# Last group of the triangle product kept on chip: diagonal-tile matmuls and PE transposes replace the block-diagonal load and the DRAM round trip

A Trainium2 kernel in raw Bass, reviewed for correctness before it was run.

## The reference

~~~python
import numpy as np
import jax
import jax.numpy as jnp
def _softmax(x, axis=-1):
    return jax.nn.softmax(x, axis=axis)
def _gelu(x):
    return jax.nn.gelu(x, approximate=True)
def _silu(x):
    return jax.nn.silu(x)
def _sigmoid(x):
    return jax.nn.sigmoid(x)
def _layernorm(x, axis=-1, eps=1e-05):
    m = jnp.mean(x, axis=axis, keepdims=True)
    v = jnp.var(x, axis=axis, keepdims=True)
    return (x - m) / jnp.sqrt(v + eps)
def _scatter_add(tgt, idx, src, axis=0):
    return tgt.at[idx].add(src)
def _segment_sum(src, seg, n):
    return jax.ops.segment_sum(src, seg, n)
kernel_name = 'mk_conv_preact_d2_conv_nhwc128_r4_c935c3'
def setup_inputs(seed: int=0):
    np.random.seed(seed)
    _w = jnp.asarray
    def _rec_inputs():
        import jax
        import jax.numpy as jnp
        _gk = jax.random.key(seed)
        x = -0.000125 + 0.9999 * jax.random.normal(jax.random.fold_in(_gk, 1), (16, 32, 32, 32), jnp.float32)
        return x
    x = _rec_inputs()
    def _L0_conv_setup():
        import jax, jax.numpy as jnp
        import numpy as np
        N, L, D = (16, 32, 32)
        H, C = (8, 16)
        EPS = 1e-05
        key = jax.random.key(seed)
        ks = jax.random.split(key, 10)
        s = 0.02
        return {'z': jax.random.normal(ks[0], (N, L, L, D), dtype=jnp.float32), 'ln_w': jnp.ones((D,), jnp.float32), 'ln_b': jnp.zeros((D,), jnp.float32), 'Wq': jax.random.normal(ks[1], (D, H * C), jnp.float32) * s, 'Wk': jax.random.normal(ks[2], (D, H * C), jnp.float32) * s, 'Wv': jax.random.normal(ks[3], (D, H * C), jnp.float32) * s, 'Wg': jax.random.normal(ks[4], (D, H * C), jnp.float32) * s, 'bg': jnp.zeros((H * C,), jnp.float32), 'Wo': jax.random.normal(ks[5], (H * C, D), jnp.float32) * s, 'bo': jnp.zeros((D,), jnp.float32)}
    _L0_conv_all = _L0_conv_setup()
    _L0_conv_in = {k: v for k, v in _L0_conv_all.items() if k in ('ln_w', 'ln_b', 'Wq', 'Wk', 'Wv', 'Wg', 'bg', 'Wo', 'bo')}
    del _L0_conv_all
    def _L1_conv_setup():
        import jax, jax.numpy as jnp
        import numpy as np
        EPS = 1e-05
        AXIS = 1
        def _sparse_norm(x, alpha, beta):
            m = jnp.mean(x)
            v = jnp.var(x)
            nv = jax.lax.stop_gradient((x - m) * jax.lax.rsqrt(v + EPS))
            return alpha * nv + beta
        def _lin(x, W, b):
            return jnp.einsum('bijc,oc->bijo', x, W) + b
        key = jax.random.key(seed)
        ks = jax.random.split(key, 8)
        L, Cin, Cd = (128, 32, 32)
        g = 1.0 / np.sqrt(2.0)
        std_proj = g * np.sqrt(2.0 / (Cin + Cd))
        std_gate = np.sqrt(2.0 / (Cin + Cd))
        def w(k, o, i, s):
            return (jax.random.normal(k, (o, i), jnp.float32) * s).astype(jnp.float32)
        return {'z': jax.random.normal(ks[0], (1, L, L, Cin), jnp.float32), 'alpha_in': jnp.ones((1,), jnp.float32), 'beta_in': jnp.zeros((1,), jnp.float32), 'W_la': w(ks[1], Cd, Cin, std_proj), 'b_la': jnp.zeros((Cd,), jnp.float32), 'W_ga': w(ks[2], Cd, Cin, std_gate), 'b_ga': jnp.zeros((Cd,), jnp.float32), 'W_lb': w(ks[3], Cd, Cin, std_proj), 'b_lb': jnp.zeros((Cd,), jnp.float32), 'W_gb': w(ks[4], Cd, Cin, std_gate), 'b_gb': jnp.zeros((Cd,), jnp.float32), 'alpha_o': jnp.ones((1,), jnp.float32), 'beta_o': jnp.zeros((1,), jnp.float32), 'W_go': w(ks[5], Cin, Cin, std_gate), 'b_go': jnp.zeros((Cin,), jnp.float32), 'W_lo': w(ks[6], Cin, Cd, std_proj), 'b_lo': jnp.zeros((Cin,), jnp.float32)}
    _L1_conv_all = _L1_conv_setup()
    _L1_conv_in = {k: v for k, v in _L1_conv_all.items() if k in ('alpha_in', 'beta_in', 'W_la', 'b_la', 'W_ga', 'b_ga', 'W_lb', 'b_lb', 'W_gb', 'b_gb', 'alpha_o', 'beta_o', 'W_go', 'b_go', 'W_lo', 'b_lo')}
    del _L1_conv_all
    return {'x': x, 'L0_conv_ln_w': _L0_conv_in['ln_w'], 'L0_conv_ln_b': _L0_conv_in['ln_b'], 'L0_conv_Wq': _L0_conv_in['Wq'], 'L0_conv_Wk': _L0_conv_in['Wk'], 'L0_conv_Wv': _L0_conv_in['Wv'], 'L0_conv_Wg': _L0_conv_in['Wg'], 'L0_conv_bg': _L0_conv_in['bg'], 'L0_conv_Wo': _L0_conv_in['Wo'], 'L0_conv_bo': _L0_conv_in['bo'], 'L1_conv_alpha_in': _L1_conv_in['alpha_in'], 'L1_conv_beta_in': _L1_conv_in['beta_in'], 'L1_conv_W_la': _L1_conv_in['W_la'], 'L1_conv_b_la': _L1_conv_in['b_la'], 'L1_conv_W_ga': _L1_conv_in['W_ga'], 'L1_conv_b_ga': _L1_conv_in['b_ga'], 'L1_conv_W_lb': _L1_conv_in['W_lb'], 'L1_conv_b_lb': _L1_conv_in['b_lb'], 'L1_conv_W_gb': _L1_conv_in['W_gb'], 'L1_conv_b_gb': _L1_conv_in['b_gb'], 'L1_conv_alpha_o': _L1_conv_in['alpha_o'], 'L1_conv_beta_o': _L1_conv_in['beta_o'], 'L1_conv_W_go': _L1_conv_in['W_go'], 'L1_conv_b_go': _L1_conv_in['b_go'], 'L1_conv_W_lo': _L1_conv_in['W_lo'], 'L1_conv_b_lo': _L1_conv_in['b_lo']}
def reference(x, L0_conv_ln_w, L0_conv_ln_b, L0_conv_Wq, L0_conv_Wk, L0_conv_Wv, L0_conv_Wg, L0_conv_bg, L0_conv_Wo, L0_conv_bo, L1_conv_alpha_in, L1_conv_beta_in, L1_conv_W_la, L1_conv_b_la, L1_conv_W_ga, L1_conv_b_ga, L1_conv_W_lb, L1_conv_b_lb, L1_conv_W_gb, L1_conv_b_gb, L1_conv_alpha_o, L1_conv_beta_o, L1_conv_W_go, L1_conv_b_go, L1_conv_W_lo, L1_conv_b_lo):
    import jax
    import jax.numpy as jnp
    def _L0_conv_ref(z, ln_w, ln_b, Wq, Wk, Wv, Wg, bg, Wo, bo):
        import jax, jax.numpy as jnp
        import numpy as np
        N, L, D = (16, 32, 32)
        H, C = (8, 16)
        EPS = 1e-05
        n, l, _, d = z.shape
        mu = jnp.mean(z, axis=-1, keepdims=True)
        var = jnp.var(z, axis=-1, keepdims=True)
        zn = (z - mu) * jax.lax.rsqrt(var + EPS) * ln_w + ln_b
        q = (zn @ Wq).reshape(n, l, l, H, C)
        k = (zn @ Wk).reshape(n, l, l, H, C)
        v = (zn @ Wv).reshape(n, l, l, H, C)
        g = jax.nn.sigmoid(zn @ Wg + bg).reshape(n, l, l, H, C)
        att = jnp.einsum('iabhc,jabhc->ijabh', q, k) * (1.0 / np.sqrt(C))
        att = jax.nn.softmax(att, axis=1)
        o = jnp.einsum('ijabh,jabhc->iabhc', att, v) * g
        out = o.reshape(n, l, l, H * C) @ Wo + bo
        return out
    def _L1_conv_ref(z, alpha_in, beta_in, W_la, b_la, W_ga, b_ga, W_lb, b_lb, W_gb, b_gb, alpha_o, beta_o, W_go, b_go, W_lo, b_lo):
        import jax, jax.numpy as jnp
        import numpy as np
        EPS = 1e-05
        AXIS = 1
        def _sparse_norm(x, alpha, beta):
            m = jnp.mean(x)
            v = jnp.var(x)
            nv = jax.lax.stop_gradient((x - m) * jax.lax.rsqrt(v + EPS))
            return alpha * nv + beta
        def _lin(x, W, b):
            return jnp.einsum('bijc,oc->bijo', x, W) + b
        zn = _sparse_norm(z, alpha_in, beta_in)
        a = jax.nn.sigmoid(_lin(zn, W_ga, b_ga)) * _lin(zn, W_la, b_la)
        b = jax.nn.sigmoid(_lin(zn, W_gb, b_gb)) * _lin(zn, W_lb, b_lb)
        if AXIS == 1:
            k = jnp.einsum('bitc,bjtc->bijc', a, b)
        else:
            k = jnp.einsum('btic,btjc->bijc', a, b)
        kn = _sparse_norm(k, alpha_o, beta_o)
        return jax.nn.sigmoid(_lin(zn, W_go, b_go)) * _lin(kn, W_lo, b_lo)
    def _gn(v, G=32, eps=1e-05):
        B_, H_, W_, C_ = v.shape
        g = v.reshape(B_, H_, W_, G, C_ // G)
        m = jnp.mean(g, axis=(1, 2, 4), keepdims=True)
        s = jnp.var(g, axis=(1, 2, 4), keepdims=True)
        return ((g - m) / jnp.sqrt(s + eps)).reshape(v.shape)
    def _ln_c(v, eps=1e-06):
        m = jnp.mean(v, axis=-1, keepdims=True)
        s = jnp.var(v, axis=-1, keepdims=True)
        return (v - m) / jnp.sqrt(s + eps)
    def _ln_t(v, eps=1e-05):
        m = jnp.mean(v, axis=-1, keepdims=True)
        s = jnp.var(v, axis=-1, keepdims=True)
        return (v - m) / jnp.sqrt(s + eps)
    def _to_tokens(v):
        B_, H_, W_, C_ = v.shape
        return v.reshape(B_, H_ * W_, C_)
    def _from_tokens(t, like):
        return t.reshape(like.shape)
    x = x + _L0_conv_ref(_gn(x), L0_conv_ln_w, L0_conv_ln_b, L0_conv_Wq, L0_conv_Wk, L0_conv_Wv, L0_conv_Wg, L0_conv_bg, L0_conv_Wo, L0_conv_bo)
    x = x + _L1_conv_ref(_gn(x), L1_conv_alpha_in, L1_conv_beta_in, L1_conv_W_la, L1_conv_b_la, L1_conv_W_ga, L1_conv_b_ga, L1_conv_W_lb, L1_conv_b_lb, L1_conv_W_gb, L1_conv_b_gb, L1_conv_alpha_o, L1_conv_beta_o, L1_conv_W_go, L1_conv_b_go, L1_conv_W_lo, L1_conv_b_lo)
    return x
_drawn_inputs = setup_inputs
def setup_inputs(seed=0):
    import zlib
    import numpy as np
    out = dict(_drawn_inputs(seed))
    spreads = {'L0_conv_ln_w': (1.0, 0.6),
     'L0_conv_ln_b': (0.0, 0.8),
     'L0_conv_bg': (0.0, 0.8),
     'L0_conv_bo': (0.0, 0.1),
     'L1_conv_b_la': (0.0, 0.324),
     'L1_conv_b_ga': (0.0, 0.649),
     'L1_conv_b_lb': (0.0, 0.293),
     'L1_conv_b_gb': (0.0, 0.487),
     'L1_conv_b_go': (0.0, 0.471),
     'L1_conv_b_lo': (0.0, 0.3)}
    factors = {'L0_conv_Wq': 8.0,
     'L0_conv_Wk': 8.0,
     'L0_conv_Wv': 8.0,
     'L0_conv_Wg': 8.0,
     'L0_conv_Wo': 8.0}
    for name, (base, spread) in spreads.items():
        noise = np.random.default_rng([zlib.crc32(name.encode()), seed]).standard_normal(out[name].shape)
        drawn = base * np.exp(spread * noise) if base else spread * noise
        out[name] = jnp.asarray(drawn.astype(out[name].dtype))
    for name, factor in factors.items():
        out[name] = (out[name] * factor).astype(out[name].dtype)
    return out
~~~

## The kernel before

This version passed the check below.

Parts that the change does not touch are left out, as marked.

~~~python
import concourse.bass as bass
from concourse import mybir
from contextlib import ExitStack
f32 = mybir.dt.float32
f16 = mybir.dt.float16
bf16 = mybir.dt.bfloat16
ACT = mybir.ActivationFunctionType
ALU = mybir.AluOpType
AX = mybir.AxisListType
N, L, D, H, C = 16, 32, 32, 8, 16
A2, A4 = 4, 8
SB = 4
NS = L // SB
QS = SB * A4
COLS = QS * N
HP = H // 2
EPS = 1e-5
HI, LO = 0, 1
def build(nc, x, ln_w, ln_b, Wq, Wk, Wv, Wg, bg, Wo, bo, al_in, be_in, W_la, b_la, W_ga, b_ga,
          W_lb, b_lb, W_gb, b_gb, al_o, be_o, W_go, b_go, W_lo, b_lo, out):
    ctx = ExitStack()
    with ctx:
        def sb(name, shape, dt=f32):
            return ctx.enter_context(nc.sbuf_tensor(name, shape, dt))
        sem_names = {}
        def sem(name):
            s = ctx.enter_context(nc.semaphore(name))
# ... lines 28 to 37 left out
        Z = sb("Z", [128, 2, A4, 2, A2, D, SB], f16)
        t_sb = sb("t_sb", [128, 2, QS, H, N], f16)
        S_sb = sb("S_sb", [128, QS, A2, N])
        PP = sb("PP", [128, 2, QS, 128], f16)
        P2 = PP[:, 0].rearrange("p q (k m) -> p q k m", k=2)
        PT = PP[:, 1]
# ... lines 44 to 48 left out
        nmax = sb("nmax", [128, 2, 32])
        ident = sb("ident", [128, 128])
        ident16 = sb("ident16", [128, 128], f16)
        seqsum = sb("seqsum", [128, 128])
# ... lines 53 to 101 left out
        (Bgo, Blo, Ain, Bin, Aout, Bout, V, RV, KR, KS, KT, CV, T0, BGH, RW, BOH, BLH) = range(17)
        gn_sq = th[:, :, :, :].rearrange("p k h c -> p (k h c)").rearrange("p (e m) -> p e m", e=A2)
        gn_x = [S_sb[:, 16 * k:16 * k + 16].rearrange("p q a n -> p (q a n)") for k in (0, 1)]
        z1 = [t_sb[:, k].rearrange("p q h i -> p (q h i)").rearrange("p (a n b) -> p a n b", a=A4, n=N)
              for k in (HI, LO)]
        z1f = [v.rearrange("p (f n b) -> p f n b", f=A4, n=4)
               for v in (zc[:, :, :, :, :].rearrange("p k a b d -> p (k a b d)"), sq[:, :])]
        a_buf = [u_sb[:, 2 * k:2 * k + 2].rearrange("p h q i -> p (h q i)")
                 .rearrange("p (c i) -> p c i", c=D) for k in (0, 1)]
        b_buf = [u_sb[:, 4 + 2 * k:6 + 2 * k].rearrange("p h q i -> p (h q i)")
                 .rearrange("p (c i) -> p c i", c=D) for k in (0, 1)]
        x_perm = u_sb[:, :, :, :].rearrange("p h q i -> p (h q i)").rearrange("p (b e d) -> p b e d", b=L, e=A2)
        bbd = [PP[:, :, :, :].rearrange("p k q m -> p (k q m)").bitcast(f32)
               .rearrange("p (n c j) -> p n c j", n=4, j=L), x_tok[:, :, :, :].rearrange("p a b c -> p (a b c)").rearrange("p (n c j) -> p n c j", n=4, j=L)]
        gt = [S_sb[:, 4 * k:4 * k + 4].rearrange("p q a n -> p (q a n)")
              .rearrange("p (m c a) -> p m (c a)", a=A2, m=2) for k in range(3)]
        x1_nfb = xT[:, :].rearrange("p (b f n) -> p b n f", f=A4, n=N)
        k_sb = og[:, :, :].rearrange("p h c -> p (h c)")
        kT = th[:, :, :, :].rearrange("p k h c -> p (k h c)")
        tg = Z[:, :, :, :, :, :, :].rearrange("p r f k e d b -> p (r f k e d b)").bitcast(f32)
        x2 = tg[:, 4096:8192]
        tg = tg[:, 0:4096]
        pair_n = lambda v, u: v[:, :, 2 * u:2 * u + 2]
        unit4 = lambda v, u: pair_n(v.rearrange("p (b n f) -> p b n f", n=N, f=A4), u)
        unit = lambda v, u: unit4(v, u).rearrange("p b n f -> p b (n f)")
        unit_ps = lambda bank: bank[:, :].rearrange("p (f n b) -> p b n f", f=A4, n=2)
        kT_u = lambda u: kT.rearrange("p (f m) -> p f m", f=A4)[:, :, 64 * u:64 * u + 64]
        z1_u = lambda p, u: z1[p][:, :, 2 * u:2 * u + 2].rearrange("p f n b -> p f (n b)")
        bank_lo = lambda u: PS[(7, 0, 3, 4, 5, 6, 7, 0)[UNITS.index(u)]]
        out_tok = u_sb[:, :, :, :].rearrange("p h q i -> p (h q i)").rearrange("p (a b d) -> p a b d", a=A2, b=L)
        zn_dram = nc.dram_tensor("zn_dram", [N, A4, NS, 2, A2, D * SB], f16, kind="Internal").ap()
        k_dram = nc.dram_tensor("k_dram", [D, A4, A2, N * L], f32, kind="Internal").ap()
        PS = [ctx.enter_context(nc.psum_tensor(f"PS{i}", [128, 512], f32)) for i in range(8)]
        bank_tg = lambda i: PS[i % 3]
        bank_s = lambda i: PS[3 + i % 2]
        bank_b = lambda i: PS[5 + i % 2]
        bank_u = lambda i: PS[(5, 3, 4, 6)[i % 4]]
# ... lines 139 to 191 left out
        w_mm = sem("w_mm")
        x1_ok = sem("x1_ok")
        x1_sq = sem("x1_sq")
        x1_st = sem("x1_st")
        g2_ok = sem("g2_ok")
        g2_mm = sem("g2_mm")
        bbd_z = sem("bbd_z")
        z1_m = [sem("z1_m0"), sem("z1_m1")]
        z1_h = sem("z1_h")
        z1_l = [sem("z1_l0"), sem("z1_l1")]
        pj_mm = sem("pj_mm")
        pj_th = sem("pj_th")
        pj_ok = sem("pj_ok")
        bbd_ld = [sem("bbd_ld0"), sem("bbd_ld1")]
        k_mm = sem("k_mm")
        k_cp = sem("k_cp")
        k_sq = sem("k_sq")
        k_st = [sem("k_st0"), sem("k_st1")]
        kT_ld = [sem(f"kT_ld{g}") for g in range(4)]
        go_mm = sem("go_mm")
        go_th = sem("go_th")
        k_ok = sem("k_ok")
        ks_mm = sem("ks_mm")
        lo_mm = sem("lo_mm")
        lo_s = sem("lo_s")
        lo_g = sem("lo_g")
        x2_ok = [sem("x2_ok0"), sem("x2_ok1")]
        x2_mm = sem("x2_mm")
        x2_cp = [sem("x2_cp0"), sem("x2_cp1")]
        out_st = sem("out_st")
        LZ, LV = 7, 4
        LOOPS = (NS - 4) // 2
        UNITS = (0, 2, 4, 1, 3, 5, 6, 7)
        POOL_UNITS = (0, 2, 1, 3)
        NZ_MASKS, NZ_Z = 15, 3
        WTS, WTS2 = 16 * 9, 16 * 16
        def bcast(ap, axis, n):
            v = ap.unsqueeze(axis)
            return v.to_broadcast([n if i == axis else s for i, s in enumerate(v.shape)])
        edb = lambda z: z.rearrange("p e b d -> p e d b")
        def wait_zn(engine, j):
            if j == 0:
                engine.wait_ge(ln_0, LZ)
            else:
                engine.wait_ge(ln_z, LZ * j)
        block = ctx.enter_context(nc.Block())
        x_src = x.rearrange("n (f e) b c -> (n f) e (b c)", e=A2)
        out_dst = out.rearrange("n (f e) b c -> (n f) e (b c)", e=A2)
        def sp_store(sp, j, par):
            wait_zn(sp, j)
            sp.dma_start(zn_dram.rearrange("n f s k e m -> (n f) s (k e m)")[:, bass.ds(j, 1)],
                         zn_tok[:, par].rearrange("p k e d b -> p (k e d b)").unsqueeze(1)).then_inc(zn_st[par], 16)
        def sp_period(sp, j, par, half, last=False):
            sp.wait_ge(zT_ok, j + 1)
            if j == 1:
                sp.wait_ge(s_mm, 4)
            for e in range(A2):
                rows = slice(D * e, D * e + D)
                sp.dma_start(zbd[rows, e], znT[rows]).then_inc(zbd_ld, 16)
            if not last:
                sp_store(sp, j + 1, 1 - par)
            else:
                sp.wait_ge(u_mm, 8 * (j - 1))
            sp.wait_ge(zn_st[par], 16 * (half + 1))
            for copy in range(2):
                for e in range(A2):
                    r0 = 64 * copy + N * e
                    sp.dma_start(Z[r0:r0 + N, par, :, :, e].rearrange("p f k d b -> p f k (d b)"),
                                 zn_dram[:, :, bass.ds(j, 1), :, e].rearrange("n f s k m -> n (f s) k m")
                                 ).then_inc(Z_ld[par], 16)
        def k_store(engine, g):
            engine.wait_ge(k_cp, 2 * g + 2)
            src = k_sb.rearrange("p (s c m) -> p s c m", s=2, c=8)[:, g % 2]
            dst = k_dram[:, :, :, 128 * g:128 * g + 128]
            engine.dma_start(dst.rearrange("(c8 c4) f e m -> c4 (f e) c8 m", c4=4)
                             .rearrange("c4 i c8 m -> (c4 i) c8 m"), src).then_inc(k_st[g % 2], 16)
        def k_load(engine, g):
            engine.wait_ge(k_st[g % 2], 16 * (g // 2 + 1))
            for e in range(A2):
                engine.dma_start(kT.rearrange("p (f m) -> p f m", f=A4)[D * e:D * e + D, :, 128 * g:128 * g + 128],
                                 k_dram[:, :, e, 128 * g:128 * g + 128]).then_inc(kT_ld[g], 16)
        @block.sync
        def _(sp):
# ... lines 275 to 302 left out
            for it in range(LOOPS):
                for i in range(2):
                    sp_period(sp, 2 * it + 3 + i, 1 - i, it + 1 + i)
            sp_period(sp, NS - 1, 1, NS // 2 - 1, last=True)
            def bbd_load(g):
                sp.wait_ge(pj_ok, 16 * (g + 1))
                if g == 0:
                    sp.wait_ge(bbd_z, 2)
                if g >= 2:
                    sp.wait_ge(k_mm, 2 * (g - 1))
                for n in range(4):
                    rows = slice(L * n, L * n + L)
                    sp.dma_start(bbd[g % 2][rows, n].rearrange("p c j -> p (c j)"),
                                 b_buf[g % 2][rows].rearrange("p c j -> p (c j)")).then_inc(bbd_ld[g % 2], 16)
            bbd_load(0)
            bbd_load(1)
            k_store(sp, 0)
            k_load(sp, 0)
            bbd_load(2)
            k_store(sp, 1)
            k_load(sp, 1)
            bbd_load(3)
            k_store(sp, 2)
            k_load(sp, 2)
            k_store(sp, 3)
            k_load(sp, 3)
            for i in range(0, NS, 2):
                for m in (i, i + 1):
                    sp.wait_ge(x2_cp[m % 2], m // 2 + 1)
                sp.dma_start(out_dst[:, :, SB * D * i:SB * D * (i + 2)],
                             out_tok[:, :, SB * i:SB * (i + 2)].rearrange("p e b d -> p e (b d)")).then_inc(out_st, 16)
            sp.wait_ge(out_st, 16 * (NS // 2))
        def pool_ln_front(pool, j, par):
            z = zc[:, par].rearrange("p e b d -> p e (b d)").rearrange("p e (b d) -> p e b d", d=D)
            if j >= 2:
                wait_zn(pool, j - 2)
            nc.gpsimd.tensor_tensor(z, x_tok[:, :, bass.ds(j * SB, SB), :],
                                    bcast(bcast(gn_r[:, :], 1, SB), 1, A2), ALU.mult).then_inc(ln_z, 1)
            pool.wait_ge(ln_z, LZ * (j - 1) + 1)
            zf = zc[:, par].rearrange("p e b d -> p (e b) d")
            nc.gpsimd.tensor_tensor(zf, zf, bcast(gn_sh[:, :], 1, A2 * SB), ALU.add).then_inc(ln_z, 1)
        def pool_ln_back(pool, j, par):
            zf = zc[:, par].rearrange("p e b d -> p (e b) d")
            pool.wait_ge(ln_v, LV * (j + 1))
# ... lines 347 to 356 left out
        def pool_norm(pool, m, ks):
            pool.wait_ge(p_rec, 2 * m + ks[0] // 2 + 1)
            for k in ks:
                P = S_sb[:, 8 * k:8 * k + 8].rearrange("p q a n -> p (q a) n")
                nc.gpsimd.tensor_tensor(P, P, bcast(rden[:, 32 * k:32 * k + 32], 2, N), ALU.mult).then_inc(p_nrm, 1)
        def p_low(engine, ops, m, ks):
            for k in ks:
                P = S_sb[:, 8 * k:8 * k + 8].rearrange("p q a n -> p q (a n)")
# ... lines 365 to 393 left out
        def z1_low(engine, ops, g, done):
            halves = 2 if g == 0 else 1
            for k in range(halves):
                fs = slice(A4 // halves * k, A4 // halves * (k + 1))
                engine.wait_ge(z1_h, g + k + 1 + (g > 0))
                ops.tensor_tensor(z1[LO][:, fs, 4 * g:4 * g + 4], z1f[g % 2][:, fs], z1[HI][:, fs, 4 * g:4 * g + 4],
# ... lines 400 to 411 left out
        def _(pool):
            nc.gpsimd.memset(minus_half[:, :], -0.5).then_inc(zeros_z, 1)
            seq = seqsum[:, :].rearrange("p (n f) -> p n f", f=A4)
            chn = chsum[:, :].rearrange("p (e c) -> p e c", c=D)
            nc.gpsimd.memset(ident[:, :], 0.0).then_inc(zeros_z, 1)
            nc.gpsimd.memset(seqsum[:, :], 1.0 / (L * L)).then_inc(zeros_z, 1)
            nc.gpsimd.memset(headmask[:, :], 1.0).then_inc(zeros_z, 1)
            nc.gpsimd.memset(chsum[:, :], 0.0).then_inc(zeros_z, 1)
            pool.wait_ge(zeros_z, 5)
            nc.gpsimd.affine_select(out=ident[:, :], in_=ident[:, :], compare_op=ALU.not_equal, fill=1.0, base=0,
                                    pattern=[[-1, 128]], channel_multiplier=1).then_inc(zeros_z, 1)
            nc.gpsimd.affine_select(out=seq, in_=seq, compare_op=ALU.is_ge, fill=0.0, base=0,
# ... lines 424 to 431 left out
            for k in range(A2):
                if k:
                    pool.wait_ge(zeros_z, 10 + k)
                nc.gpsimd.affine_select(out=chn, in_=chn, compare_op=ALU.not_equal, fill=1.0 / (L * L), base=-D * k,
                                        pattern=[[0, A2], [-1, D]], channel_multiplier=1).then_inc(zeros_z, 1)
            nc.gpsimd.tensor_copy(ident16[:, :], ident[:, :]).then_inc(zeros_z, 1)
            chunk = lambda e: x_tok[:, e].rearrange("p b d -> p (b d)")
            for k in range(2):
# ... lines 440 to 484 left out
        def act_znT(act, j):
# ... lines 486 to 489 left out
            dst = znT[:, :, :].rearrange("p k c -> p (k c)").rearrange("p (k f n) -> p k f n", f=A4, n=N)
            nc.scalar.copy(dst, src).then_inc(zT_ok, 1)
        def act_weights(act):
            for r in range(2):
# ... lines 494 to 498 left out
        def act_period(act, j, par, half, tail=True, B=True, A=True, LN=True):
# ... lines 500 to 567 left out
            if tail:
                p_high((0, 1, 2) if A else range(4))
            if A:
                t_high(range(3, H))
# ... lines 572 to 583 left out
        def _(act):
# ... lines 585 to 606 left out
            for g in range(A2):
                rows = slice(D * g, D * g + D)
                nc.scalar.mul(A_bd[rows, HI, :, g], PS[1][rows, 0:256].rearrange("p (h d) -> p h d", h=H),
                              0.25).then_inc(wprep_a, 1)
            act.wait_ge(wts_in, WTS)
# ... lines 612 to 633 left out
            def z1_high(g):
                if g == 0:
                    act.wait_ge(z1_m[0], 4)
                else:
                    act.wait_ge(z1_m[1], 4 * g)
                halves = 2 if g == 0 else 1
                for k in range(halves):
                    fs = slice(A4 // halves * k, A4 // halves * (k + 1))
                    nc.scalar.copy(z1[HI][:, fs, 4 * g:4 * g + 4], z1f[g % 2][:, fs]).then_inc(z1_h, 1)
            z1_high(0)
            def gates(g):
                for f in range(A4):
                    if A4 * g + f in (2, 6, 13):
                        z1_high((2, 6, 13).index(A4 * g + f) + 1)
                    i = A4 * g + f
                    act.wait_ge(pj_mm, i + 1)
                    if i >= 3:
                        act.wait_ge(pj_ok, 2 * (i - 2))
                    nc.scalar.activation(gt[i % 3].rearrange("p m x -> p (m x)"), PS[i % 3][:, 0:256],
                                         ACT.Tanh, scale=0.5).then_inc(pj_th, 1)
            def k_copies(g):
                if g == 0:
                    act.wait_ge(z1_l[1], 2)
                for h in range(2):
                    i = 2 * g + h
                    act.wait_ge(k_mm, i + 1)
                    if g >= 2:
                        act.wait_ge(k_st[g % 2], 16)
                    dst = k_sb.rearrange("p (s c m) -> p s c m", s=2, c=8)[:, g % 2, 4 * h:4 * h + 4]
                    nc.scalar.activation(dst.rearrange("p c m -> p (c m)"), PS[3 + i % 4][:, :], ACT.Identity,
                                         accum_out=ksum[:, 0, i:i + 1]).then_inc(k_cp, 1)
                    nc.scalar.activation(sq[:, 512 * h:512 * h + 512], PS[3 + i % 4][:, :], ACT.Square,
                                         accum_out=ksum[:, 1, i:i + 1]).then_inc(k_sq, 1)
            gates(0)
            gates(1)
            k_copies(0)
            gates(2)
            k_copies(1)
            gates(3)
            k_copies(2)
            act.wait_ge(g2_ok, 9)
            def out_gates(js):
                for j in js:
                    act.wait_ge(go_mm, j + 1)
                    nc.scalar.activation(unit4(tg, j), unit_ps(PS[j % 3]), ACT.Tanh,
                                         bias=col[:, BGH:BGH + 1], scale=0.5).then_inc(go_th, 1)
            out_gates(range(0, 6))
            k_copies(3)
            out_gates((6, 7))
            act.wait_ge(k_ok, 8)
            for u in UNITS:
                act.wait_ge(lo_mm, UNITS.index(u) + 1)
                nc.scalar.activation(unit4(x2, u), unit_ps(bank_lo(u)), ACT.Identity, bias=col[:, CV:CV + 1], scale=col[:, KS:KS + 1]).then_inc(lo_s, 1)
            for i in range(0, NS, 2):
                act.wait_ge(x2_mm, i + 1)
                nc.scalar.copy(out_tok[:, :, SB * i:SB * i + SB].rearrange("p e b d -> p b e d"),
                               PS[1 + i % 3][:, :].rearrange("p (b e d) -> p b e d", b=SB, e=A2)).then_inc(x2_cp[0], 1)
        def dve_ln_centre(dve, j, par):
            z = zc[:, par].rearrange("p e b d -> p (e b) d")
            if j == 0:
                dve.wait_ge(ln_0, 2)
            else:
                dve.wait_ge(ln_z, LZ * (j - 1) + 2)
            nc.vector.tensor_reduce(ln_mu[:, par], z, op=ALU.add, axis=AX.X).then_inc(ln_v, 1)
            dve.wait_ge(ln_v, LV * j + 1)
            nc.vector.scalar_tensor_tensor(out=z, in0=bcast(ln_mu[:, par], 2, D), scalar=-1.0 / D, in1=z,
                                           op0=ALU.mult, op1=ALU.add).then_inc(ln_v, 1)
# ... lines 701 to 729 left out
        def dve_period(dve, j, par, tail=True, B=True, A=True, LN=True, stats=True):
# ... lines 731 to 749 left out
            def gate_o(ks):
                for k in ks:
                    dve.wait_ge(o_mm, HP * s + k + 1)
                    dve.wait_ge(g_th, HP * s + k + 1)
                    nc.vector.scalar_tensor_tensor(out=og[:, k], in0=th[:, par, k], scalar=1.0, in1=bank_o(k)[:, :],
                                                   op0=ALU.add, op1=ALU.mult).then_inc(o_ok, 1)
            for h in range(H if A else 0):
                if h == 3 and B:
                    gate_o(range(A2))
# ... lines 759 to 772 left out
            for k in range(4 if A else 0):
                S = bank_s(k)[:, :].rearrange("p (r n) -> p r n", n=N)
# ... lines 775 to 792 left out
        def dve_weights2(dve):
            dve.wait_ge(zeros_w2, 1)
            dve.wait_ge(wprep_a, 9)
            for g in range(A2):
                rows = slice(D * g, D * g + D)
                for kind in range(2):
                    nc.vector.tensor_copy(W1_bd[rows, HI, kind, :, :, g].rearrange("p m d -> p (m d)"),
                                          w12_f[rows, 64 * kind:64 * kind + 64]).then_inc(wprep2, 1)
                nc.vector.tensor_copy(Wgo_bd[rows, HI, g], w12_f[rows, 128:160]).then_inc(wprep2, 1)
                nc.vector.tensor_copy(Wlo_bd[rows, g], w12_f[rows, 160:192]).then_inc(wprep2, 1)
            dve.wait_ge(wprep2, 16)
            for g in range(A2):
# ... lines 805 to 834 left out
        def _(dve):
# ... lines 836 to 889 left out
            for g in range(A2):
                rows = slice(D * g, D * g + D)
                nc.vector.scalar_tensor_tensor(out=A_bd[rows, LO, :, g], in0=PS[1][rows, 0:256]
                                               .rearrange("p (h d) -> p h d", h=H), scalar=0.25,
                                               in1=A_bd[rows, HI, :, g], op0=ALU.mult,
                                               op1=ALU.subtract).then_inc(wprep, 1)
            dve_ln_centre(dve, 1, 1)
# ... lines 897 to 940 left out
            for i in range(4 * A4):
                g, f = divmod(i, A4)
                if f == 0 and g >= 2:
                    dve.wait_ge(k_mm, 2 * (g - 1))
                    dve.wait_ge(bbd_ld[g % 2], 64 * (g // 2))
                dve.wait_ge(pj_th, i + 1)
                lin = PS[i % 3][:, 256:512].rearrange("p (m c a) -> p m c a", a=A2, m=2)
                for m, dst in ((0, a_buf), (1, b_buf)):
                    nc.vector.scalar_tensor_tensor(out=dst[g % 2][:, :, A2 * f:A2 * f + A2],
                                                   in0=gt[i % 3][:, m].rearrange("p (c a) -> p c a", a=A2),
                                                   scalar=1.0, in1=lin[:, m], op0=ALU.add,
                                                   op1=ALU.mult).then_inc(pj_ok, 1)
                if i == 2:
                    z1_low(dve, nc.vector, 1, z1_l[0])
            def kstep(n, ins):
                ins.then_inc(k_ok, 1)
                dve.wait_ge(k_ok, n)
            dve.wait_ge(k_cp, 8)
            dve.wait_ge(k_sq, 8)
            kstep(1, nc.vector.tensor_reduce(ksum2[:, :], ksum[:, :, :], op=ALU.add, axis=AX.X))
            dve.wait_ge(ks_mm, 1)
            kstep(2, nc.vector.tensor_copy(g2[:, 0, 0:2], PS[7][:, 0:2]))
            kstep(3, nc.vector.scalar_tensor_tensor(out=col[:, V:V + 1], in0=g2[:, 0, 0:1], scalar=g2[:, 0, 0:1],
                                                    in1=g2[:, 0, 1:2], op0=ALU.mult, op1=ALU.subtract))
            kstep(4, nc.vector.tensor_scalar(col[:, RV:RV + 1], col[:, V:V + 1], -1.0, EPS, ALU.mult, ALU.add))
            kstep(5, nc.vector.tensor_scalar(col[:, T0:T0 + 1], g2[:, 0, 0:1], -1.0, None, ALU.mult))
            dve.wait_ge(rsq_k, 1)
            kstep(6, nc.vector.tensor_scalar(col[:, KS:KS + 1], col[:, KR:KR + 1], col[:, Aout:Aout + 1], 0.5,
                                             ALU.mult, ALU.mult))
            dve.wait_ge(g2_ok, 18)
            kstep(7, nc.vector.tensor_scalar(col[:, KT:KT + 1], col[:, KS:KS + 1], col[:, T0:T0 + 1],
                                             col[:, BOH:BOH + 1], ALU.mult, ALU.add))
            kstep(8, nc.vector.tensor_scalar(col[:, CV:CV + 1], col[:, KT:KT + 1], col[:, RW:RW + 1],
                                             col[:, BLH:BLH + 1], ALU.mult, ALU.add))
            dve.wait_ge(go_th, 8)
            for i, u in enumerate(UNITS):
                dve.wait_ge(lo_s, i + 1)
                nc.vector.scalar_tensor_tensor(out=unit(x2, u), in0=unit(tg, u), scalar=1.0, in1=unit(x2, u),
                                               op0=ALU.add, op1=ALU.mult).then_inc(lo_g, 1)
                if u not in POOL_UNITS:
                    dve.wait_ge(lo_g, i + 1)
                    nc.vector.tensor_tensor(unit4(x2, u), unit4(x2, u), pair_n(x1_nfb, u), ALU.add).then_inc(x2_ok[1], 1)
            for i in range(1, NS, 2):
                dve.wait_ge(x2_mm, i + 1)
                nc.vector.tensor_copy(out_tok[:, :, SB * i:SB * i + SB].rearrange("p e b d -> p b e d"),
                                      PS[1 + i % 3][:, :].rearrange("p (b e d) -> p b e d", b=SB, e=A2)
                                      ).then_inc(x2_cp[1], 1)
        def mm(o, l, r, start=True, stop=True):
            return nc.tensor.matmul(o, l, r, start=start, stop=stop)
        def split_mm(o, wt, mv):
            mm(o, wt[HI], mv[HI], True, False)
            mm(o, wt[LO], mv[HI], False, False)
            return mm(o, wt[HI], mv[LO], False, True)
        def pe_znT(pe, j, par):
            wait_zn(pe, j)
# ... lines 996 to 999 left out
            for k in (HI, LO):
                for b in range(SB):
                    at = 128 * (SB * k + b)
                    last = nc.tensor.transpose(zt[:, at:at + 128], tok[:, k, :, b], ident16[:, :])
            last.then_inc(zT_mm, 1)
        def pe_t(pe, j, hs=range(H)):
            if hs[0] == 0:
# ... lines 1007 to 1014 left out
        def pe_gate(pe, j, ks):
            for k in ks:
                if k < 3:
                    pe.wait_ge(t_lo, H * j + H - 2 + k)
                else:
                    pe.wait_ge(g_th, HP * j + 1)
            for n, (w, z) in enumerate(((HI, HI), (LO, HI), (HI, LO))):
                for k in ks:
                    rows = slice(D * k, D * k + D)
                    last = mm(bank_tg(H + k)[:, :], Wg_s[rows, w], znT[rows, z], n == 0, n == 2)
                    if n == 2:
                        last.then_inc(g_mm, 1)
        def pe_scores(pe, j, ks):
            if ks[0] == 0:
# ... lines 1029 to 1032 left out
            for k in ks:
# ... lines 1034 to 1037 left out
                for q in range(8 * k, 8 * k + 8):
                    last = split_mm(bank_s(k)[:, 64 * (q % 8):64 * (q % 8) + 64],
                                    [t_sb[:, p, q].rearrange("p h i -> p (h i)") for p in (HI, LO)],
                                    [zbd[:, :, p, N * q:N * q + N] for p in (HI, LO)])
                last.then_inc(s_mm, 1)
        def pe_PT(pe, s, ks):
            if ks[0] == 0 and s >= 1:
                pe.wait_ge(o_ok, HP * s)
            for k in ks:
# ... lines 1047 to 1049 left out
                for q in range(8 * k, 8 * k + 8):
                    last = nc.tensor.transpose(bank_b(k)[:, :].bitcast(f16)[:, 128 * (q % 8):128 * (q % 8) + 128],
                                               P2[:, q].rearrange("p k m -> p (k m)"), ident16[:, :])
                last.then_inc(pt_mm, 1)
        def pe_u(pe, s, par, half):
            pe.wait_ge(Z_ld[par], 128 * (half + 1))
            for k in range(8):
# ... lines 1057 to 1060 left out
                for q in range(4 * k, 4 * k + 4):
                    b, f = divmod(q, A4)
                    o = bank_u(k)[:, 128 * (q % 4):128 * (q % 4) + 128]
                    Zq = Z[:, par, f].rearrange("p k e d b -> p k (e d) b")[:, :, :, b]
                    mm(o, Zq[:, HI], PT[:, q], True, False)
                    last = mm(o, Zq[:, LO], PT[:, q], False, True)
                last.then_inc(u_mm, 1)
        def pe_o(pe, s):
            pe.wait_ge(u_ok, 8 * (s + 1))
            for r in range(2):
                for c in range(HP):
                    for k in range(A2):
                        rows = slice(D * k, D * k + D)
                        last = mm(bank_o(k)[32 * c:32 * c + 32],
                                  Wv_p[rows, 2 * c + r].rearrange("p r c -> p (r c)"),
                                  u_sb[rows, 2 * c + r].rearrange("p q i -> p (q i)"), r == 0, r == 1)
                        if r == 1 and c == HP - 1:
                            last.then_inc(o_mm, 1)
        def pe_out(pe, s):
            for k in range(A2):
                pe.wait_ge(o_ok, HP * s + k + 1)
                last = mm(bank_w[D * k:D * k + D], Wo_h[:, :], og[:, k])
            last.then_inc(w_mm, 1)
        def pe_period(pe, j, par, half, B=True, A=True):
            s = j - 2
# ... lines 1086 to 1115 left out
            pe_out(pe, s)
        @block.tensor
        def _(pe):
            pe.wait_ge(wts_in, WTS)
            pe.wait_ge(zeros_z, NZ_MASKS)
            for k in range(2):
                last = nc.tensor.transpose(PS[4][:, D * k:D * k + D], wq_in[:, k], ident[0:D, 0:D])
            last.then_inc(wT_mm, 1)
            pe.wait_ge(gn_ok, 4)
            mm(PS[0][:, 0:2 * D], seqsum[:, :], gn_sum[:, :, :].rearrange("p k d -> p (k d)")).then_inc(gn_mm, 1)
            pe.wait_ge(xp_ok, A2)
            for i in range(NS):
                if i >= 2:
                    pe.wait_ge(xT_ok, i - 1)
                for b in range(SB):
                    last = nc.tensor.transpose(PS[2 + i % 2][:, 128 * b:128 * b + 128],
                                               x_perm[:, SB * i + b].rearrange("p e d -> p (e d)"), ident[:, :])
                last.then_inc(xT_mm, 1)
                if i == 5:
                    pe_znT(pe, 0, 0)
                if i == 4:
                    pe.wait_ge(wprep, 3)
                    for h in range(H):
                        last = mm(PS[1][:, D * h:D * h + D], wqTm[:, h], wkT[:, :])
                    last.then_inc(wT_mm, 1)
            pe.wait_ge(wts2_in, WTS2)
            nc.tensor.transpose(PS[6][:, 0:128], w1_in[:, :, :].rearrange("p g d -> p (g d)"),
                                ident[:, :]).then_inc(wT_mm, 1)
            nc.tensor.transpose(PS[6][:, 128:192], w2_in[:, :, :].rearrange("p g d -> p (g d)"),
                                ident[0:64, 0:64]).then_inc(wT_mm, 1)
            pe.wait_ge(xT_ok, NS)
            pe.wait_ge(wprep, 7)
# ... lines 1148 to 1155 left out
            pe.wait_ge(g2_ok, 1)
            mm(PS[0][:, 0:2 * N], chsum[:, :], g2[:, 0:2].rearrange("p k n -> p (k n)")).then_inc(g2_mm, 1)
            pe.wait_ge(g2_ok, 8)
            mm(PS[1][:, 0:1], allsum[:, 0], col[:, V:V + 1]).then_inc(g2_mm, 1)
            mm(PS[2][:, 0:1], Wlo_bd[:, :, :].rearrange("p e d -> p (e d)"), ones_col[:, :]).then_inc(g2_mm, 1)
            pe.wait_ge(g2_ok, 10)
            def project(g):
                for f in range(A4):
# ... lines 1164 to 1167 left out
                    if i >= 3:
                        pe.wait_ge(pj_ok, 2 * (i - 2))
                    o = PS[i % 3][:, :]
                    zz = [z1[p][:, f, 4 * g:4 * g + 4].rearrange("p n b -> p (n b)") for p in (HI, LO)]
                    W = [W1_bd[:, p].rearrange("p k m d e -> p (k m d e)") for p in (HI, LO)]
                    mm(o, ones_bf[:, :], B1[:, :, :, :, :].rearrange("p k m d e -> p (k m d e)"), True, False)
                    if news:
                        pe.wait_ge(z1_h, 1 + f // 4 if g == 0 else g + 2)
                    mm(o, zz[HI], W[HI], False, False)
                    mm(o, zz[HI], W[LO], False, False)
                    if news:
                        pe.wait_ge(z1_l[g // 2], (1 + f // 4, 3, 1, 2)[g])
                    mm(o, zz[LO], W[HI], False, True).then_inc(pj_mm, 1)
            def triangle(g):
                pe.wait_ge(bbd_ld[g % 2], 64 * (g // 2 + 1))
                for h in range(2):
                    i = 2 * g + h
                    if i >= 4:
                        pe.wait_ge(k_sq, i - 3)
                    for c in range(16 * h, 16 * h + 16):
                        c8, c4 = divmod(c, 4)
                        last = mm(PS[3 + i % 4][L * c4:L * c4 + L, 128 * (c8 % 4):128 * (c8 % 4) + 128],
                                  a_buf[g % 2][:, c], bbd[g % 2][:, :, c])
                    last.then_inc(k_mm, 1)
            project(0)
            project(1)
            triangle(0)
            project(2)
            triangle(1)
            project(3)
            triangle(2)
            def out_gates(js):
                for j in js:
                    if j < 3:
                        pe.wait_ge(pj_ok, 64)
                    else:
                        pe.wait_ge(go_th, j - 2)
                    split_mm(PS[j % 3][:, :], [Wgo_bd[:, p].rearrange("p e d -> p (e d)") for p in (HI, LO)],
                             [z1_u(p, j) for p in (HI, LO)]
                             ).then_inc(go_mm, 1)
            out_gates(range(0, 6))
            triangle(3)
            out_gates((6,))
            pe.wait_ge(k_ok, 1)
            mm(PS[7][:, 0:2], allsum[:, 1], ksum2[:, :]).then_inc(ks_mm, 1)
            out_gates((7,))
            def lo(u):
                mm(bank_lo(u)[:, :], Wlo_bd[:, :, :].rearrange("p e d -> p (e d)"), kT_u(u)).then_inc(lo_mm, 1)
            for u, engine_sem, n in ((0, k_ok, 2),
                                     (2, go_th, 8),
                                     (4, k_sq, 8), (1, k_sq, 8), (3, k_sq, 8), (5, k_sq, 8),
                                     (6, lo_s, 1), (7, lo_s, 2)):
                pe.wait_ge(engine_sem, n)
                pe.wait_ge(kT_ld[u // 2], 64)
                lo(u)
            for i in range(NS):
                if i == 0:
                    pe.wait_ge(x2_ok[0], len(POOL_UNITS))
                    pe.wait_ge(x2_ok[1], len(UNITS) - len(POOL_UNITS))
                if i >= 3:
                    pe.wait_ge(x2_cp[(i - 3) % 2], (i - 3) // 2 + 1)
                for b in range(SB):
                    at = 128 * (SB * i + b)
                    last = nc.tensor.transpose(PS[1 + i % 3][:, 128 * b:128 * b + 128], x2[:, at:at + 128], ident[:, :])
                last.then_inc(x2_mm, 1)
_INS = ["x", "L0_conv_ln_w", "L0_conv_ln_b", "L0_conv_Wq", "L0_conv_Wk", "L0_conv_Wv", "L0_conv_Wg", "L0_conv_bg",
        "L0_conv_Wo", "L0_conv_bo", "L1_conv_alpha_in", "L1_conv_beta_in", "L1_conv_W_la", "L1_conv_b_la",
        "L1_conv_W_ga", "L1_conv_b_ga", "L1_conv_W_lb", "L1_conv_b_lb", "L1_conv_W_gb", "L1_conv_b_gb",
        "L1_conv_alpha_o", "L1_conv_beta_o", "L1_conv_W_go", "L1_conv_b_go", "L1_conv_W_lo", "L1_conv_b_lo"]
def kernel(**inputs):
    import numpy as _np
    import concourse.bacc as _bacc
# ... lines 1240 to 1242 left out
    for name in _INS:
        a = _np.ascontiguousarray(inputs[name])
        arrays[f"in_{name}"] = a
        args.append(nc.dram_tensor(f"in_{name}", a.shape, mybir.dt.from_np(a.dtype), kind="ExternalInput").ap())
    out = nc.dram_tensor("out_x", (N, L, L, D), f32, kind="ExternalOutput").ap()
# ... lines 1248 to 1251 left out
~~~

## The change

The fourth group of four samples used to wait for a block-diagonal copy of `b`, then travel to `k_dram` and back to get its channels onto partitions. This version multiplies each sample's 32-row block directly, so the product lands as (sample, j) on partitions. ACT copies it into `k_last` in (i, c) order, PE transposes it in eight 128x128 blocks, and DVE writes the result into the last columns of `kT`. Output gates are reordered around this work, so that the tail of the kernel no longer waits for those DMAs.

~~~diff
--- before.py
+++ after.py
@@ -116,8 +116,9 @@
         gt = [S_sb[:, 4 * k:4 * k + 4].rearrange("p q a n -> p (q a n)")
               .rearrange("p (m c a) -> p m (c a)", a=A2, m=2) for k in range(3)]
         x1_nfb = xT[:, :].rearrange("p (b f n) -> p b n f", f=A4, n=N)
         k_sb = og[:, :, :].rearrange("p h c -> p (h c)")
+        k_last = k_sb[:, 1024:2048]
         kT = th[:, :, :, :].rearrange("p k h c -> p (k h c)")
         tg = Z[:, :, :, :, :, :, :].rearrange("p r f k e d b -> p (r f k e d b)").bitcast(f32)
         x2 = tg[:, 4096:8192]
         tg = tg[:, 0:4096]
@@ -206,13 +207,15 @@
         k_mm = sem("k_mm")
         k_cp = sem("k_cp")
         k_sq = sem("k_sq")
         k_st = [sem("k_st0"), sem("k_st1")]
-        kT_ld = [sem(f"kT_ld{g}") for g in range(4)]
+        kT_ld = [sem(f"kT_ld{g}") for g in range(3)]
         go_mm = sem("go_mm")
         go_th = sem("go_th")
         k_ok = sem("k_ok")
         ks_mm = sem("ks_mm")
+        k3_mm = sem("k3_mm")
+        k3_ok = sem("k3_ok")
         lo_mm = sem("lo_mm")
         lo_s = sem("lo_s")
         lo_g = sem("lo_g")
         x2_ok = [sem("x2_ok0"), sem("x2_ok1")]
@@ -320,13 +323,10 @@
             k_load(sp, 0)
             bbd_load(2)
             k_store(sp, 1)
             k_load(sp, 1)
-            bbd_load(3)
             k_store(sp, 2)
             k_load(sp, 2)
-            k_store(sp, 3)
-            k_load(sp, 3)
             for i in range(0, NS, 2):
                 for m in (i, i + 1):
                     sp.wait_ge(x2_cp[m % 2], m // 2 + 1)
                 sp.dma_start(out_dst[:, :, SB * D * i:SB * D * (i + 2)],
@@ -659,9 +659,14 @@
                     act.wait_ge(k_mm, i + 1)
                     if g >= 2:
                         act.wait_ge(k_st[g % 2], 16)
                     dst = k_sb.rearrange("p (s c m) -> p s c m", s=2, c=8)[:, g % 2, 4 * h:4 * h + 4]
-                    nc.scalar.activation(dst.rearrange("p c m -> p (c m)"), PS[3 + i % 4][:, :], ACT.Identity,
+                    if g < 3:
+                        dst, src = dst.rearrange("p c m -> p (c m)"), PS[3 + i % 4][:, :]
+                    else:
+                        dst = k_last.rearrange("p (i c) -> p c i", c=D)[:, 16 * h:16 * h + 16]
+                        src = PS[3 + i % 4][:, :].rearrange("p (c i) -> p c i", c=16)
+                    nc.scalar.activation(dst, src, ACT.Identity,
                                          accum_out=ksum[:, 0, i:i + 1]).then_inc(k_cp, 1)
                     nc.scalar.activation(sq[:, 512 * h:512 * h + 512], PS[3 + i % 4][:, :], ACT.Square,
                                          accum_out=ksum[:, 1, i:i + 1]).then_inc(k_sq, 1)
             gates(0)
@@ -676,11 +681,11 @@
                 for j in js:
                     act.wait_ge(go_mm, j + 1)
                     nc.scalar.activation(unit4(tg, j), unit_ps(PS[j % 3]), ACT.Tanh,
                                          bias=col[:, BGH:BGH + 1], scale=0.5).then_inc(go_th, 1)
-            out_gates(range(0, 6))
+            out_gates(range(0, 2))
             k_copies(3)
-            out_gates((6, 7))
+            out_gates(range(2, A4))
             act.wait_ge(k_ok, 8)
             for u in UNITS:
                 act.wait_ge(lo_mm, UNITS.index(u) + 1)
                 nc.scalar.activation(unit4(x2, u), unit_ps(bank_lo(u)), ACT.Identity, bias=col[:, CV:CV + 1], scale=col[:, KS:KS + 1]).then_inc(lo_s, 1)
@@ -972,8 +977,12 @@
                                              col[:, BOH:BOH + 1], ALU.mult, ALU.add))
             kstep(8, nc.vector.tensor_scalar(col[:, CV:CV + 1], col[:, KT:KT + 1], col[:, RW:RW + 1],
                                              col[:, BLH:BLH + 1], ALU.mult, ALU.add))
             dve.wait_ge(go_th, 8)
+            for h in range(2):
+                dve.wait_ge(k3_mm, h + 1)
+                nc.vector.tensor_copy(kT.rearrange("p (f m) -> p f m", f=A4)[:, 4 * h:4 * h + 4, 384:512],
+                                      PS[3 + h][:, :].rearrange("p (f m) -> p f m", f=4)).then_inc(k3_ok, 1)
             for i, u in enumerate(UNITS):
                 dve.wait_ge(lo_s, i + 1)
                 nc.vector.scalar_tensor_tensor(out=unit(x2, u), in0=unit(tg, u), scalar=1.0, in1=unit(x2, u),
                                                op0=ALU.add, op1=ALU.mult).then_inc(lo_g, 1)
@@ -1204,22 +1213,43 @@
                         pe.wait_ge(go_th, j - 2)
                     split_mm(PS[j % 3][:, :], [Wgo_bd[:, p].rearrange("p e d -> p (e d)") for p in (HI, LO)],
                              [z1_u(p, j) for p in (HI, LO)]
                              ).then_inc(go_mm, 1)
-            out_gates(range(0, 6))
-            triangle(3)
-            out_gates((6,))
+            def triangle_last():
+                pe.wait_ge(pj_ok, 64)
+                for h in range(2):
+                    pe.wait_ge(k_sq, h + 3)
+                    for c in range(16 * h, 16 * h + 16):
+                        for n in range(4):
+                            rows = slice(L * n, L * n + L)
+                            last = mm(PS[5 + h][rows, L * (c % 16):L * (c % 16) + L], b_buf[1][rows, c], a_buf[1][rows, c])
+                    last.then_inc(k_mm, 1)
+            def transpose_last():
+                pe.wait_ge(k_cp, 8)
+                pe.wait_ge(k_sq, 6)
+                for f in range(A4):
+                    last = nc.tensor.transpose(PS[3 + f // 4][:, 128 * (f % 4):128 * (f % 4) + 128],
+                                               k_last[:, 128 * f:128 * f + 128], ident[:, :])
+                    if f % 4 == 3:
+                        last.then_inc(k3_mm, 1)
+            out_gates(range(0, 2))
+            triangle_last()
+            out_gates(range(2, 6))
+            transpose_last()
             pe.wait_ge(k_ok, 1)
             mm(PS[7][:, 0:2], allsum[:, 1], ksum2[:, :]).then_inc(ks_mm, 1)
-            out_gates((7,))
+            out_gates((6, 7))
             def lo(u):
                 mm(bank_lo(u)[:, :], Wlo_bd[:, :, :].rearrange("p e d -> p (e d)"), kT_u(u)).then_inc(lo_mm, 1)
             for u, engine_sem, n in ((0, k_ok, 2),
                                      (2, go_th, 8),
-                                     (4, k_sq, 8), (1, k_sq, 8), (3, k_sq, 8), (5, k_sq, 8),
+                                     (4, k3_ok, 1), (1, k3_ok, 2), (3, k_sq, 8), (5, k_sq, 8),
                                      (6, lo_s, 1), (7, lo_s, 2)):
                 pe.wait_ge(engine_sem, n)
-                pe.wait_ge(kT_ld[u // 2], 64)
+                if u < 6:
+                    pe.wait_ge(kT_ld[u // 2], 64)
+                else:
+                    pe.wait_ge(k3_ok, 2)
                 lo(u)
             for i in range(NS):
                 if i == 0:
                     pe.wait_ge(x2_ok[0], len(POOL_UNITS))
~~~

## The check

The check is the build for the chip, then a run in the instruction-level simulator with its race detector on. The run must end, and the outputs must be finite and agree with the reference within bounds. The ways it can end:

A. it passes
B. a data race: two accesses to the same memory (SBUF, PSUM or DRAM) that nothing orders, a PSUM bank conflict among them
C. a semaphore race: a wait that different increments can meet, or an increment or clear that is not ordered with a wait and can change what the wait sees
D. deadlock or hang: instructions wait on each other for ever, whether the build finds the cycle, the simulator stops, or the run times out
E. NaN or inf turns up in an output or on the way
F. wrong values: finite, but they differ from the reference by more than the check allows
G. a read of memory that was never written or still holds another tile's data, or an access out of bounds
H. the build refuses the kernel: no space, an operand or instruction that the hardware rules do not allow, or a check of the builder such as low-precision accumulation
I. the chip stops the program with an error

## The review, before the run

**Layout.** `a_buf` and `b_buf` hold (n, t) on partitions and (c, i) or (c, j) along the row. `mm(PS[5 + h][rows, ...], b_buf[1][rows, c], a_buf[1][rows, c])` gives partition 32n+j and column 32(c%16)+i, summed over t within one sample.
- The copy writes `k_last` at 32i+c. With i = 4f+e this is 128f+32e+c, so block f transposes to partition (e c) and column (n j).
- That is the layout `k_load` gave: `kT[D*e:D*e+D, :, m]`. Columns 384:512 are samples 12 to 15. `PS[3 + h]` holds f = 4h..4h+3, matching `4 * h:4 * h + 4`.

**Inputs of `triangle_last`.** `pj_ok` reaches 2·32 = 64, which covers every DVE write of group 3. DVE's overwrite of `b_buf[1]` still waits for `bbd_ld[1]` 64 and `k_mm` 4, both from group 1 and both kept. Nothing shown still needs `bbd_ld[1]` at 128.

**PSUM banks.**
- PS[5] and PS[6] were last read as i = 2 and 3. `pe.wait_ge(k_sq, h + 3)` covers both.
- PS[3] and PS[4] were last read as i = 4 and 5. `pe.wait_ge(k_sq, 6)` covers both.
- `lo(4)` takes PS[3] after `k3_ok` 1, and `lo(1)` takes PS[4] after `k3_ok` 2.
- `lo(3)` and `lo(5)` take PS[5] and PS[6] after `k_sq` 8.
- PS[7] stays guarded by `k_ok` 2 and PS[0] by `go_th` 8.

**SBUF reuse.** `k_last` is slot 1 of `k_sb`. Its group 1 store is awaited by `act.wait_ge(k_st[g % 2], 16)`. PE reads it after `k_cp` 8. DVE's columns of `kT` are disjoint from the three remaining DMA loads. Units 6 and 7 read columns 384..511 and wait for `k3_ok` 2; units 0 to 5 need only `kT_ld[0..2]`, each 4·16 = 64. `out_tok` overwrites `u_sb` only after `x2_mm`, long after the triangle reads.

**Progress.**
- PE issues `triangle_last` after gates 0 and 1. ACT runs those gates, then `k_copies(3)`, then gates 2 to 7.
- PE's gate 3 needs `go_th` 1 and gate 4 needs 2, both available before the copies. Gate 5 needs 3, which follows the copies, whose matmuls are already issued.
- `transpose_last` needs `k_cp` 8, with no dependence on later PE work.
- DVE's `kstep(1)` needs only the copies, so PE passes `k_ok` 1 and issues the sum and gates 6 and 7.
- `go_th` 8 then frees DVE for the `k3` copies before `lo(4)` needs them. ACT's wait for `k_ok` 8 comes after its gates. No cycle is found.
- Each touched semaphore has one incrementing engine: `k_mm` totals 6+2, `k3_mm` 2, `k3_ok` 2.

**Tiles and written bits.** The four matmuls per channel use tiles (32n, 32n), sharing a bank across different row tiles. The Trainium skill's PSUM page reports collisions per bank and 32-partition quadrant; each row tile here has its own quadrant. Its TensorE page says matmuls complete in program order, so one increment on the last is sound. 32x32 fp32 tiles at these positions already appear in `pe_o`. Each matmul is its own start and stop, as in the old `triangle`, so clearing written-bits loses no partial sum.

**Statistics and numerics.** `ksum` sums each partition's row and `allsum` mixes all partitions, so the new partition order is harmless. Dropping the structural zeros leaves the same products.

**Least trust.** The Identity copy for group 3 now passes three-dimensional `dst` and `src` with `accum_out=ksum[:, 0, i:i + 1]`. The sum must run over both free dimensions (512 values). A sum over only the innermost 32, or a shape check, would break the mean. The accumulator is described as running along the free data of one instruction into one value, so the total should hold. Second is the shared bank across row tiles, if the simulator judges by bank alone.

Chances: A 0.83, B 0.05, C 0.01, D 0.02, E 0.01, F 0.04, G 0.01, H 0.03, I 0.00

Forecast: A

## The result

The version failed with a data race.

~~~text
RaceCondition: Single-core race (core 0)
WRITE(sq) without proper synchronization with prior op WRITE(sq) which is Activation instruction #346, but this WRITE is only synchronized with Activation instructions through #344.
Prior Instruction I-1301 : ACT Activation out=[dt.float32@sq_set:[[1024, 128], [1, 512]], dt.float32@ksum_set+12:[[16, 128], [1, 1]]] in=[dt.float32@PS3_set:[[512, 128], [1, 512]], 0, 1, 0] func=ActivationFunctionType.Square  update:S[k_sq]++1
Current Instruction I-1314 : ACT Activation out=[dt.float32@sq_set:[[1024, 128], [1, 512]], dt.float32@ksum_set+14:[[16, 128], [1, 1]]] in=[dt.float32@PS5_set:[[512, 128], [1, 512]], 0, 1, 0] func=ActivationFunctionType.Square  update:S[k_sq]++1
~~~

## The repair

A later version passed the same check. Against the failing version:

~~~diff
--- before.py
+++ after.py
@@ -657,18 +657,19 @@
                 for h in range(2):
                     i = 2 * g + h
                     act.wait_ge(k_mm, i + 1)
                     if g >= 2:
                         act.wait_ge(k_st[g % 2], 16)
                     dst = k_sb.rearrange("p (s c m) -> p s c m", s=2, c=8)[:, g % 2, 4 * h:4 * h + 4]
                     if g < 3:
                         dst, src = dst.rearrange("p c m -> p (c m)"), PS[3 + i % 4][:, :]
                     else:
+                        act.wait_ge(k_sq, i - 1)
                         dst = k_last.rearrange("p (i c) -> p c i", c=D)[:, 16 * h:16 * h + 16]
                         src = PS[3 + i % 4][:, :].rearrange("p (c i) -> p c i", c=16)
                     nc.scalar.activation(dst, src, ACT.Identity,
                                          accum_out=ksum[:, 0, i:i + 1]).then_inc(k_cp, 1)
                     nc.scalar.activation(sq[:, 512 * h:512 * h + 512], PS[3 + i % 4][:, :], ACT.Square,
                                          accum_out=ksum[:, 1, i:i + 1]).then_inc(k_sq, 1)
             gates(0)
             gates(1)
             k_copies(0)
~~~

## Why

**The buffer.** `k_copies` sends the Square output to `sq[:, 512 * h:512 * h + 512]`, which is indexed by `h` and not by `i`. Copies i = 4 and i = 6 (both `h` = 0) therefore write the same 512 columns, as do i = 5 and i = 7. In the message, `ksum_set+12` and `ksum_set+14` are `ksum[:, 1, 4]` and `ksum[:, 1, 6]`, since the second plane starts at 8. The inputs agree: PS3 for i = 4 and PS5 for i = 6. The clash is group 2's first Square against group 3's first Square.

**What the checker wants.** Both writes are on ACT, yet program order on that engine did not satisfy it. The later write must follow a semaphore chain that proves the earlier one complete, or an explicit drain. The chain may pass through another engine, and an increment by a later ACT compute instruction covers earlier ones. The words "through #344" show this prefix rule.

**The chain before the change.**
- ACT ran `k_copies(2)` and then the output gates.
- PE ran `out_gates(range(0, 6))` before `triangle(3)`. Gate j = 3 waits `go_th` 1 and j = 5 waits `go_th` 3. Those increments come from Tanh instructions that stand after `k_copies(2)` on ACT.
- The matmul that raised `k_mm` to 7 stood after those waits, so ACT's wait for `k_mm` 7 also proved Squares 4 and 5 complete.

The order was a by-product of waits that guard the gate banks.

**The chain after the change.** PE runs only gates 0 and 1 before `triangle_last`, and both take the `j < 3` branch, `pe.wait_ge(pj_ok, 64)`. `triangle_last` waits for the same count and for `k_sq` 3 and 4, which prove no Square later than 2 and 3.
- `pj_ok` 64 is DVE's second write for i = 31, made after `pj_th` 32, the last Tanh of `gates(3)`.
- On ACT that Tanh is followed by Identity 4 and then Square 4. If Square 4 is #346, the Tanh is #344. This matches the message exactly.
- `k_st[1]` at 16 reaches back only to the copies of group 1.

**Earlier groups.** They were safe by a similar accident. For i = 2 and 3, `project(2)` waits up to `pj_ok` 42, hence for the Tanh of i = 20, which follows `k_copies(0)`. For i = 4 and 5, `project(3)` waits up to `pj_ok` 58, hence for the Tanh of i = 28, which follows `k_copies(1)`.

**The repair.** It is one line, `act.wait_ge(k_sq, i - 1)`, in the `g == 3` branch. For i = 6 it waits for 5, so Squares 0 to 4 are complete. For i = 7 it waits for 6, so Square 5 is too. Only Square instructions raise `k_sq` in the printed code, one each, so the count names the right instruction. They stand earlier on ACT, so the wait cannot block for ever. The order is real, not a silenced check. The line has no unrelated part, and the new matmuls, transposes and `k3_ok` handoff passed unchanged.

**Not settled.** The run stopped at the first race. That i = 7 against i = 5 has the same gap follows from the counts but was not run.

## On a chip

Probably only the checker objects: in the printed code nothing reads `sq` after these Squares, and their useful results go to separate columns of `ksum`, so the order of the two `sq` writes should not reach the output. This rests on the code, parts of which are left out; no chip run is shown. A reader of `sq` could change the case, for the Trainium skill's VectorE page reports stale same-engine reads when no semaphore stands between two consecutive instructions, with a ScalarE accumulator output among the examples.

## The review in hindsight

The forecast was A, with 0.05 on B. The paragraph "SBUF reuse" goes through `k_last`, `kT` and `out_tok` and never lists `sq`, though the Square beside the edited copy writes it in every group. No count was named for its reuse.

The review had the needed facts in hand. It wrote that "`pe.wait_ge(k_sq, h + 3)` covers both" and meant PS[5] and PS[6]. The same count proves no Square later than 2 and 3, while i = 6 and 7 rewrite the columns of Squares 4 and 5. Its "Progress" list notes that PE's gate 3 needs `go_th` 1, but treats that wait only as a possible deadlock. It did not ask what else the wait had ordered when it stood before `triangle(3)`.

The index `512 * h` in the printed line, with a period of two copies, would have shown the reuse. The place named as least trusted, the `accum_out` of the three-dimensional copy, was sound in the passing version.

## What to carry to other kernels

When work is moved ahead of a wait, list everything that wait ordered through other engines, and not only the bank it was written for. Include scratch outputs that nobody reads: here the race detector demanded a semaphore chain between two ACT writes of the same bytes. For a buffer indexed by a short period, take each reuse and name the semaphore count that proves the previous writer, and any reader, complete. A wait on that writer's own counter, as in the repair, does not depend on how the other engines are scheduled.
